# Causal distance attention, multi-head attention and gated channel-mixing layers over eight sequences

A Trainium2 kernel in raw Bass, and a series of changes to it. Each change is traced through the code, then its result is given.

Each of eight images passes through distance attention (`att1`), a gated feed-forward block (`ffn2`), causal attention with 16 heads in four groups (`att3`) and a second feed-forward block (`ffn4`). Every engine runs its own instruction stream, and `schedule` interleaves the attention slots of one image with feed-forward and projection chunks of its neighbours. In a slot PE fills `max_bank` with scores for DVE's row maxima and `exp_bank` with scores for ACT's exponentials, and it accumulates the value products in `o_bank`. The feed-forward blocks reuse `tm`, `pb`, `sq` and the two `side` banks. Counting semaphores order all of this, with wait values computed from the image, group, slot and head.

## The inputs

The reference program's inputs, by name, type and shape:

~~~text
L0_attn_a_x: float32 [8, 1024, 256]
L0_attn_a_wq: float32 [256, 256]
L0_attn_a_bq: float32 [256]
L0_attn_a_wk: float32 [256, 256]
L0_attn_a_bk: float32 [256]
L0_attn_a_wv: float32 [256, 256]
L0_attn_a_bv: float32 [256]
L0_attn_a_wo: float32 [256, 256]
L0_attn_a_bo: float32 [256]
L0_attn_a_w3d: float32 [3, 256]
L0_attn_a_b3d: float32 [3]
L0_attn_b_Wkqv: float32 [16, 256, 48]
L0_attn_b_bkqv: float32 [16, 48]
L0_ffn_W_r: float32 [256, 256]
L0_ffn_W_k: float32 [256, 256]
L0_ffn_W_v: float32 [256, 256]
L0_ffn_mu_r: float32 [256]
L0_ffn_mu_k: float32 [256]
~~~

## The kernel

This version passes the check below. Parts that the changes do not touch are left out, as marked.

~~~python
from contextlib import ExitStack
import concourse.bass as bass
from concourse import mybir
F32 = mybir.dt.float32
BF16 = mybir.dt.bfloat16
ALU = mybir.AluOpType
ACT = mybir.ActivationFunctionType
AX = mybir.AxisListType
P = 128
B, S, C = 8, 1024, 256
H, HD = 16, 16
NT = S // P
NC = C // P
HALF = S // 2
TPH = HALF // P
GH = 4
NG = H // GH
H8 = P // HD
NHT = H // H8
EPS = 1e-5
SCALE = HD ** -0.5
TINY = 1e-30
LOWEST = -3.0e38
VC = C + 4
POS, ONE = C, C + 3
VW = HD + 1
HI, MID, LO = 0, 1, 2
K_SLOTS = (HI, MID, LO, HI, MID, HI)
Q_SLOTS = (HI, HI, HI, MID, MID, LO)
KROWS = HD * len(K_SLOTS)
SROWS = KROWS + 2
MAX_BANKS, EXP_BANKS = 3, 2
STACKS = 3
STACK_OF = (0, 1, 2, 0)
STACK_LOADS = (2, 1, 1)
STACK_NTH = (0, 0, 0, 1)
N_STACK_DMA = 9
KEY_PIECES = [(kt, P * kt, HALF) for kt in range(TPH)] + \
             [(kt, max(HALF, P * kt), S) for kt in range(NT)]
DIAGONAL = [q0 == P * kt for kt, q0, _ in KEY_PIECES]
NTH_DIAGONAL = [sum(DIAGONAL[:m]) for m in range(len(KEY_PIECES))]
QUERY_PIECES = [(i, 0, P * (i + 1)) for i in range(TPH)] + \
               [(i, 0, HALF) for i in range(TPH, NT)] + \
               [(i, HALF, P * (i + 1)) for i in range(TPH, NT)]
NP = len(KEY_PIECES)
assert NP == len(QUERY_PIECES) == 12
LEAD = NP + 2
SLOTS = NG * NP + LEAD + 3
DENSE = 2 * LEAD
BACK = 2 * (LEAD + (NG - 1) * NP + 6) + 1
P1_AT = [sum(S - P * j for j in range(kt)) for kt in range(NT)]
P1_COLS = sum(S - P * j for j in range(NT))
def bass_hybrid(nc, x, wq, bq, wk, bk, wv, bv, wo, bo, w3d, b3d, wkqv, bkqv, w_r, w_k, w_v,
                mu_r, mu_k, out):
    parts_dram = nc.dram_tensor("parts_dram", [B, 2, NHT, 3, HD, H8, S], BF16, kind="Internal").ap()
    nc.disable_value_cache = True
    with ExitStack() as ctx:
        def sb(name, shape, dt=F32):
            return ctx.enter_context(nc.sbuf_tensor(name, shape, dt))
        def psum(name):
            return ctx.enter_context(nc.psum_tensor(name, [P, HALF], F32))
        def sem(name):
            return ctx.enter_context(nc.semaphore(name))
        side = [psum(f"side{k}") for k in range(2)]
        max_bank = [psum(f"max_bank{k}") for k in range(MAX_BANKS)]
        exp_bank = [psum(f"exp_bank{k}") for k in range(EXP_BANKS)]
        o_bank = psum("o_bank")
        ident = sb("ident", [P, P])
        identb = sb("identb", [P, P], BF16)
        mask = sb("mask", [P, HALF])
        wvp = sb("wvp", [P, NC, C + 3])
        bias_vp = sb("bias_vp", [P, C + 3])
        wrT = sb("wrT", [P, NC, C])
        wkT = sb("wkT", [P, NC, C])
        wvT = sb("wvT", [P, NC, C])
        wkq = sb("wkq", [P, NC, 2, NHT, HD, H8])
        wv3 = sb("wv3", [P, NC, H, HD])
        bv3 = sb("bv3", [P, H, HD])
        cols = sb("cols", [P, 10])
        BV, MUR, MUK, BKQ = 0, 2, 4, 6
        xa = sb("xa", [P, NT, C])
        xb = sb("xb", [P, NT, C])
        xha = sb("xha", [P, TPH, C])
        xhb = sb("xhb", [P, TPH, C])
        xta = sb("xta", [P, NC, S])
        xtb = sb("xtb", [P, NC, 1 + S])
        st = sb("st", [P, TPH, 6])
        mv = sb("mv", [P, TPH, 2])
        var_eps = sb("var_eps", [P, TPH])
        rstd = sb("rstd", [P, TPH])
        minus_half = sb("minus_half", [P, TPH])
        vp = sb("vp", [P, NT, VC])
        neg_pos = sb("neg_pos", [P, NT, 3])
        pb = sb("pb", [P, 3, S])
        sq = sb("sq", [P, 2, 3, HALF])
        p1 = sb("p1", [P, P1_COLS])
        rinv1 = sb("rinv1", [P, NT])
        xr, xk, ka = (pb[:, k, :].rearrange("p (c n) -> p c n", c=NC) for k in range(3))
        kr = sq[:, 0, 0:2, :]
        th = sq[:, 1, 0:2, :].rearrange("p a (b c) -> p (a b) c", c=C)
        tm = sb("tm", [P, TPH, C])
        diff = tm[:, :, :].rearrange("p a b -> p (a b)").rearrange("p (c n) -> p c n", c=NC)
        x32 = sb("x32", [P, 2, HALF])
        parts = sb("parts", [P, 2, 3, HALF], BF16)
        v3 = sb("v3", [P, NT, H, VW])
        ks = [sb(f"ks{r}", [SROWS, GH, S], BF16) for r in range(STACKS)]
        qs = [sb(f"qs{r}", [SROWS, GH, S], BF16) for r in range(STACKS)]
        piece_max = sb("piece_max", [P, GH, NP])
        neg_max = sb("neg_max", [P, 2, GH, NT], BF16)
        neg_maxT = sb("neg_maxT", [GH * NT, 2, P], BF16)
        pt = sb("pt", [P, 2, GH, HALF])
        ot = sb("ot", [P, 2, HALF])
        rsum = sb("rsum", [P, TPH, GH])
        on = sb("on", [P, TPH, GH, HD])
# ... lines 115 to 121 left out
        bkq_row = rows[:, 3 * C + H * 48:3 * C + H * 48 + 2 * C].rearrange(
            "p (q t d h) -> p q t d h", q=2, t=NHT, d=HD)
        bo_all = tm[:, 0, :]
        bv_wide = tm[:, 1, :].rearrange("p (a n) -> p a n", a=NC)
        raw_loaded, rows_loaded, cleared, consts_ready, rows_ready, bv_spread, weights_ready = (
            sem(n) for n in ("raw_loaded", "rows_loaded", "cleared", "consts_ready", "rows_ready",
# ... lines 128 to 132 left out
        STAGES = ("att1", "ffn2", "proj3", "ffn4")
# ... lines 134 to 143 left out
        FF = ("ffn2", "ffn4")
# ... lines 145 to 165 left out
        def summed_after(p):
            return [t for t in range(NT) if (t if t < TPH else TPH + t) == p - 2]
        def normaliser(s, src, dst, n, ready):
            dve = nc.vector
            def statistics(h):
# ... lines 171 to 189 left out
            return statistics, apply
        def dve_normalise(s, src, dst, n, ready):
            statistics, apply = normaliser(s, src, dst, n, ready)
            statistics(0)
# ... lines 194 to 200 left out
            yield
        def dve_att1(n):
            dve = nc.vector
            def loaded(h):
                dve.wait_ge(x_loaded[h], 16 * n + 16)
            def values(t):
                dve.wait_ge(v1_full, 8 * n + t + 1)
                dve.tensor_tensor(vp[:, t, 0:C + 3], side[t % 2][:, 0:C + 3], bias_vp[:, :],
                                  ALU.add).then_inc(vp_ready, 1)
            def negate(h):
                dve.wait_ge(vp_ready, 8 * n + TPH * (h + 1))
                dve.tensor_scalar(neg_pos[:, TPH * h:TPH * (h + 1), :],
                                  vp[:, TPH * h:TPH * (h + 1), POS:POS + 3], -1.0, None,
                                  ALU.mult).then_inc(neg_ready, 1)
            def distance(p):
                kt, q0, q1 = KEY_PIECES[p]
                w = q1 - q0
                dve.wait_ge(sum_ready, NP * n + p + 1)
                dve.wait_ge(third_ready, NP * n + p + 1)
                dve.scalar_tensor_tensor(out=sq[:, p % 2, 0, 0:w], in0=sq[:, p % 2, 0, 0:w],
                                         scalar=TINY, in1=sq[:, p % 2, 2, 0:w],
                                         op0=ALU.max, op1=ALU.add).then_inc(dist2_ready, 1)
            def residual(t):
                dve.wait_ge(pv1_full, 8 * n + t + 1)
                dve.reciprocal(rinv1[:, t:t + 1], side[t % 2][:, ONE:ONE + 1]).then_inc(rinv_done, 1)
                dve.wait_ge(rinv_done, 8 * n + t + 1)
                dve.scalar_tensor_tensor(out=xa[:, t, :], in0=side[t % 2][:, 0:C],
                                         scalar=rinv1[:, t:t + 1], in1=xa[:, t, :],
                                         op0=ALU.mult, op1=ALU.add).then_inc(x1_done, 1)
            yield from dve_normalise("att1", xa, xha, n, loaded)
            yield
            values(0)
            values(1)
            yield
            values(2)
            values(3)
            negate(0)
            yield
            values(4)
            values(5)
            yield
            values(6)
            values(7)
            negate(1)
            yield
            yield
            yield
            yield
            for p in range(NP + 2):
                yield
                for t in summed_after(p):
                    residual(t)
                yield
                if p < NP:
                    distance(p)
                yield
        def dve_ffn(s, src, n, half=None):
            dve = nc.vector
            def ready(h):
                if s == "ffn2":
                    dve.wait_ge(x1_done, 8 * n + TPH * (h + 1))
                else:
                    dve.wait_ge(xb_added, 8 * n + 2 * (NG - 1) + h + 1)
            def mix(h):
                before = xtb[:, :, HALF * h:HALF * h + HALF]
                for dst, mu, done in ((xk, MUK, xk_ready), (xr, MUR, xr_ready)):
                    if h == 1:
                        dve.wait_ge((k_full if dst is xk else r_full)[s], 4 * n + 2)
                    for c in range(NC):
                        if dst is xk:
                            dve.wait_ge(diff_done[s], 4 * n + 2 * h + c + 1)
                        last = dve.scalar_tensor_tensor(
                            out=dst[:, c, :], in0=diff[:, c, :], scalar=cols[:, mu + c:mu + c + 1],
                            in1=before[:, c, :], op0=ALU.mult, op1=ALU.add)
                    last.then_inc(done[s], 1)
            def gate(h, j):
                if j == 0:
                    dve.wait_ge(xr_ready[s], 2 * n + (h + 1 if half is not None else 2))
                    if h == 1:
                        dve.wait_ge(x_added[s], 2 * n + 1)
                dve.wait_ge(th_ready[s], 4 * n + 2 * h + j + 1)
                dve.wait_ge(v_full[s], 4 * n + 2 * h + j + 1)
                dve.tensor_tensor(tm[:, 2 * j:2 * j + 2, :], th[:, 2 * j:2 * j + 2, :],
                                  side[j][:, :].rearrange("p (t c) -> p t c", c=C),
                                  ALU.mult).then_inc(tm_ready[s], 1)
            if half is not None:
                statistics, apply = normaliser(s, src, xhb, n, ready)
                statistics(half)
                yield
                apply(half)
                yield
                yield
                mix(half)
                yield
                for _ in range(4):
                    yield
                gate(half, 0)
                yield
                gate(half, 1)
                yield
                yield
                return
            yield from dve_normalise(s, src, xhb, n, ready)
            mix(0)
            yield
            for _ in range(4):
                yield
            mix(1)
            gate(0, 0)
            yield
            gate(0, 1)
            yield
            for _ in range(4):
                yield
            gate(1, 0)
            yield
            gate(1, 1)
            yield
        def dve_proj3(n):
            dve = nc.vector
            def ready(h):
                dve.wait_ge(x_added["ffn2"], 2 * n + h + 1)
            def split(j):
                r = j % 2
                if j >= 2:
                    dve.wait_ge(part_stored[r], 64 * n + 16 * (j // 2))
                else:
                    dve.wait_ge(part_stored[r], 64 * n)
                dve.wait_ge(x32_ready, 8 * n + j + 1)
                dve.tensor_copy(parts[:, r, HI, :], x32[:, r, :]).then_inc(hi_done, 1)
                dve.wait_ge(hi_done, 8 * n + j + 1)
                dve.tensor_tensor(x32[:, r, :], x32[:, r, :], parts[:, r, HI, :],
                                  ALU.subtract).then_inc(rest_done, 1)
                dve.wait_ge(rest_done, 8 * n + j + 1)
                dve.tensor_copy(parts[:, r, MID, :], x32[:, r, :]).then_inc(mid_done, 1)
            yield from dve_normalise("proj3", xa, xha, n, ready)
            yield
            yield
            for j in range(8):
                split(j)
                yield
            yield
        def dve_values3(n):
# ... lines 344 to 351 left out
            yield
        def act_transposed(s, dst, off, n, h):
            for c in range(NC):
                nc.scalar.wait_ge(tr_full[s], 4 * n + 2 * h + c + 1)
                nc.scalar.activation(dst[:, c, off + HALF * h:off + HALF * (h + 1)], side[c][:, :],
                                     ACT.Copy).then_inc(xt_ready[s], 1)
        def act_att1(n):
            act = nc.scalar
# ... lines 360 to 364 left out
            def square(p, c):
# ... lines 366 to 369 left out
                if c == 0:
                    act.wait_ge(neg_ready, 2 * n + kt // TPH + 1)
                    act.wait_ge(pb_ready, 6 * n + (3 if q1 <= HALF else 6))
                    act.wait_ge(p1_exp, NP * n + max(0, p - 1))
                mm = act.activation(sq[:, p % 2, c, 0:w], pb[:, c, q0:q1], ACT.Square,
                                    bias=neg_pos[:, kt, c:c + 1])
# ... lines 376 to 379 left out
            def transform(p, k):
# ... lines 381 to 392 left out
                else:
                    if p == 0:
                        act.wait_ge(pv1_full, 8 * n)
                    act.wait_ge(dist_done, NP * n + p + 1)
                    act.activation(p1[:, at:at + w], d, ACT.Exp, scale=-SCALE).then_inc(p1_exp, 1)
            yield
            yield
# ... lines 400 to 416 left out
            for p in range(NP + 2):
# ... lines 418 to 425 left out
                yield
        def act_ffn(s, n, half=None):
            act = nc.scalar
            def relu_k(h, j):
                act.wait_ge(k_full[s], 4 * n + 2 * h + j + 1)
                if h == 1:
                    act.wait_ge(ka_ready[s], 4 * n + j + 1)
                act.activation(kr[:, j, :], side[j][:, :], ACT.Relu).then_inc(kr_ready[s], 1)
            def sigmoid(h, j, k):
                job = 4 * n + 2 * h + j + 1
                r = th[:, 2 * j:2 * j + 2, :]
                if k == 0:
                    if h == 1:
                        act.wait_ge(tm_ready[s], 4 * n + j + 1)
                    act.wait_ge(r_full[s], job)
                    act.activation(r, side[j][:, :].rearrange("p (t c) -> p t c", c=C),
                                   ACT.Exp, scale=-1.0).then_inc(rexp_done[s], 1)
# ... lines 443 to 472 left out
        def act_proj3(n):
# ... lines 474 to 481 left out
            for j in range(8):
# ... lines 483 to 488 left out
                act.activation(x32[:, j % 2, :], side[j % 2][:, :], ACT.Identity,
                               bias=cols[:, BKQ + 2 * kq + ht:BKQ + 2 * kq + ht + 1]).then_inc(x32_ready, 1)
                yield
            yield
# ... lines 493 to 497 left out
        def pool_att1(n):
            pool = nc.gpsimd
            def select(p):
                kt, q0, _ = KEY_PIECES[p]
                if not DIAGONAL[p]:
                    return
                block = p1[:, P1_AT[kt]:P1_AT[kt] + P]
                pool.wait_ge(p1_exp, NP * n + p + 1).then_inc(p1_seen, 1)
# ... lines 506 to 514 left out
                    select(p - 2)
                yield
                if p < NP:
                    w = KEY_PIECES[p][2] - KEY_PIECES[p][1]
                    pool.wait_ge(sq_ready, NP * n + p + 1)
                    pool.tensor_tensor(sq[:, p % 2, 0, 0:w], sq[:, p % 2, 0, 0:w],
                                       sq[:, p % 2, 1, 0:w], ALU.add).then_inc(sum_ready, 1)
                yield
                yield
        def pool_ffn(s, src, n, half=None):
            pool = nc.gpsimd
            def difference(h):
                if h == 1:
                    pool.wait_ge(xr_ready[s], 2 * n + 1)
                    if half is not None:
                        pool.wait_ge(x_added[s], 2 * n + 1)
                for c in range(NC):
                    pool.wait_ge(xt_ready[s], 4 * n + 2 * h + c + 1)
                    pool.tensor_tensor(diff[:, c, :], xtb[:, c, 1 + HALF * h:1 + HALF * (h + 1)],
                                       xtb[:, c, HALF * h:HALF * (h + 1)],
                                       ALU.subtract).then_inc(diff_done[s], 1)
            def square_k(h, j):
                pool.wait_ge(kr_ready[s], 4 * n + 2 * h + j + 1)
                pool.tensor_tensor(ka[:, j, :], kr[:, j, :], kr[:, j, :],
                                   ALU.mult).then_inc(ka_ready[s], 1)
            def add(h):
                pool.wait_ge(tm_ready[s], 4 * n + 2 * h + 2)
                x_half = src[:, TPH * h:TPH * (h + 1), :]
                pool.tensor_tensor(x_half, x_half, tm[:, :, :], ALU.add).then_inc(x_added[s], 1)
            if half is not None:
                pool_rstd(s, n, half)
                yield
                yield
                difference(half)
                yield
                yield
                yield
                square_k(half, 0)
                yield
                square_k(half, 1)
                yield
                yield
                yield
                yield
                add(half)
                yield
                return
            pool_rstd(s, n, 0)
            yield
# ... lines 564 to 588 left out
        def pool_proj3(n):
# ... lines 590 to 597 left out
            for j in range(8):
                nc.gpsimd.wait_ge(mid_done, 8 * n + j + 1)
                nc.gpsimd.tensor_tensor(parts[:, j % 2, LO, :], x32[:, j % 2, :], parts[:, j % 2, MID, :],
                                        ALU.subtract).then_inc(lo_done, 1)
                yield
            yield
# ... lines 604 to 628 left out
        def sp_copy(n, h):
            nc.sync.wait_ge(x_added["ffn2"], 2 * n + h + 1)
            if not (isinstance(n, int) and n == 0):
                nc.sync.wait_ge(out_stored[h], 16 * n)
            nc.sync.dma_start(xb[:, TPH * h:TPH * (h + 1), :], xa[:, TPH * h:TPH * (h + 1), :]
                              ).then_inc(xb_copied[h], 16)
        def sp_store(n, h):
            nc.sync.wait_ge(x_added["ffn4"], 2 * n + h + 1)
            nc.sync.dma_start(out_tok[n][:, TPH * h:TPH * (h + 1), :], xb[:, TPH * h:TPH * (h + 1), :]
                              ).then_inc(out_stored[h], 16)
        def sp_stack(n, g):
# ... lines 640 to 643 left out
            elif not (isinstance(n, int) and n == 0):
                nc.sync.wait_ge(s_full, GH * NP * (NG * (n - 1) + (NG if g == 0 else g + 1)))
            for k in range(2):
                nc.sync.wait_ge(part_stored[k], 64 * n + 64)
# ... lines 648 to 659 left out
        def side_job(k, taken, value):
# ... lines 661 to 663 left out
            return side[k]
        def pe_transposed(s, src, n, h):
            nc.tensor.wait_ge(xh_ready[s], 2 * n + h + 1)
            for c in range(NC):
# ... lines 668 to 672 left out
        def pe_att1(n):
            pe = nc.tensor
            def values(t):
                if t % TPH == 0:
                    pe.wait_ge(xt_ready["att1"], 4 * n + 2 * (t // TPH) + 2)
                bank = side_job(t % 2, vp_ready, 8 * n + t + 1)
                for c in range(NC):
# ... lines 680 to 715 left out
            for p in range(NP + 2):
# ... lines 717 to 720 left out
                yield
        def pe_ffn(s, n, half=None):
            pe = nc.tensor
            def keys(h, j):
                pe.wait_ge(xk_ready[s], 2 * n + h + 1)
                bank = side_job(j, kr_ready[s], 4 * n + 2 * h + j + 1)
                for c in range(NC):
                    mm = pe.matmul(bank[:, :], wkT[:, c, P * j:P * (j + 1)], xk[:, c, :],
                                   start=(c == 0), stop=(c == NC - 1))
                mm.then_inc(k_full[s], 1)
            def pair(h, j, lhs, rhs, full, taken):
                bank = side_job(j, taken, 4 * n + 2 * h + j + 1)
# ... lines 733 to 738 left out
            def receptance(h, j):
                pe.wait_ge(xr_ready[s], 2 * n + h + 1)
                pair(h, j, xr, wrT, r_full[s], rexp_done[s])
            def values(h, j):
                pe.wait_ge(ka_ready[s], 4 * n + 2 * h + 2)
                pair(h, j, ka, wvT, v_full[s], tm_ready[s])
# ... lines 745 to 759 left out
        def pe_proj3(n):
# ... lines 761 to 768 left out
            for j in range(8):
                h, kq, ht = j // 4, (j // NHT) % 2, j % NHT
                pe.wait_ge(xt_ready["proj3"], 4 * n + 2 * h + 2)
                bank = side_job(j % 2, x32_ready, 8 * n + j + 1)
                for c in range(NC):
# ... lines 774 to 779 left out
        def pe_values3(n):
            for j in range(4):
                bank = side_job(j % 2, v3_ready, 4 * n + j + 1)
                for t in range(2):
                    at = P * (2 * j + t)
                    for c in range(NC):
                        mm = nc.tensor.matmul(bank[:, C * t:C * (t + 1)], xta[:, c, at:at + P],
                                              wv3[:, c, :, :], start=(c == 0), stop=(c == NC - 1))
                mm.then_inc(v3_full, 1)
            yield
        def negmax_group(t, s):
            g, late = divmod(t - NP, NP)
            return g if s == 1 and late == 0 and 0 <= g < NG else None
        def output_group(t, s, h):
            g, late = divmod(t - LEAD - (NP + 2 if h else TPH + 2), NP)
            return g if s == 0 and late == 0 and 0 <= g < NG else None
        def pe_att3(i, t, s):
            pe = nc.tensor
            heads = range(2 * s, 2 * s + 2)
            e = t - LEAD
            if t < NG * NP and s == 0 and t % NP == 0:
                g = t // NP
                r = STACK_OF[g]
                pe.wait_ge(stack_ready[r], 16 * N_STACK_DMA * (STACK_LOADS[r] * i + STACK_NTH[g] + 1))
            if 0 <= e < NG * NP and s == 0 and e % NP == 0:
                pe.wait_ge(crow_ready, 32 * (NG * i + e // NP + 1))
            for j in heads:
                if t < NG * NP:
                    g, m = divmod(t, NP)
                    tile, k0, k1 = QUERY_PIECES[m]
                    r = STACK_OF[g]
                    k = GH * t + j
                    pe.wait_ge(max_free, GH * NG * NP * i + max(0, k + 1 - MAX_BANKS))
                    pe.matmul(max_bank[k % MAX_BANKS][:, 0:k1 - k0], qs[r][0:KROWS, j, P * tile:P * (tile + 1)],
                              ks[r][0:KROWS, j, k0:k1], start=True, stop=True).then_inc(max_full, 1)
                if 0 <= e < NG * NP:
                    g, m = divmod(e, NP)
                    kt, q0, q1 = KEY_PIECES[m]
                    r = STACK_OF[g]
                    k = GH * e + j
                    pe.wait_ge(exp_done, GH * NG * NP * i + max(0, k + 1 - EXP_BANKS))
                    pe.matmul(exp_bank[k % EXP_BANKS][:, 0:q1 - q0], ks[r][:, j, P * kt:P * (kt + 1)],
                              qs[r][:, j, q0:q1], start=True, stop=True).then_inc(s_full, 1)
            if s == 1 and 1 <= e <= NG * NP:
                g, m = divmod(e - 1, NP)
                kt, q0, q1 = KEY_PIECES[m]
                h = 0 if m < TPH else 1
                pe.wait_ge(exp_done, GH * (NG * NP * i + e))
                if DIAGONAL[m]:
                    pe.wait_ge(sel_done, NG * NT * i + NT * g + NTH_DIAGONAL[m] + 1)
                if kt == 0:
                    pe.wait_ge(ot_ready, 8 * i + 2 * g + h)
                for j in range(GH):
                    mm = pe.matmul(o_bank[32 * j:32 * j + VW, q0 - HALF * h:q1 - HALF * h],
                                   v3[:, kt, GH * g + j, :], pt[:, (e - 1) % 2, j, 0:q1 - q0],
                                   start=(kt == 0), stop=(q1 - q0 == P), skip_group_check=True)
                mm.then_inc(pv_done, 1)
        def pe_rows3(i, t, s):
            pe = nc.tensor
            g = negmax_group(t, s)
            if g is not None:
                pe.wait_ge(negmax_ready, NG * i + g + 1)
                bank = side_job(g % 2, negmaxT_ready, NG * i + g + 1)[:, :].bitcast(BF16)
# ... lines 843 to 846 left out
            for h in range(2):
                g = output_group(t, s, h)
                if g is not None:
                    pe.wait_ge(ot_ready, 8 * i + 2 * g + h + 1)
                    bank = side_job(h, on_ready, 8 * i + 2 * g + h + 1)
# ... lines 852 to 854 left out
        def act_att3(i, t, s):
            act = nc.scalar
            e = t - LEAD
            if 0 <= e < NG * NP:
                m = e % NP
                kt, q0, q1 = KEY_PIECES[m]
                if s == 0:
                    act.wait_ge(pv_done, NG * NP * i + max(0, e - 1))
                for j in range(2 * s, 2 * s + 2):
                    k = GH * e + j
                    act.wait_ge(s_full, GH * NG * NP * i + k + 1)
                    act.activation(pt[:, e % 2, j, 0:q1 - q0], exp_bank[k % EXP_BANKS][:, 0:q1 - q0], ACT.Exp,
                                   scale=SCALE).then_inc(exp_done, 1)
            if s == 1:
                return
            for h, at in ((0, TPH + 1), (1, NP + 1)):
                if e >= at and (e - at) % NP == 0 and (e - at) // NP < NG:
                    g = (e - at) // NP
                    act.wait_ge(pv_done, NG * NP * i + NP * g + (TPH if h == 0 else NP))
                    act.wait_ge(on_full, 8 * i + max(0, 2 * g + h - 1))
                    act.activation(ot[:, h, :], o_bank[:, :], ACT.Copy).then_inc(ot_ready, 1)
        def dve_att3(i, t, s):
            dve = nc.vector
            if t < NG * NP:
                g, m = divmod(t, NP)
                tile, k0, k1 = QUERY_PIECES[m]
                w = k1 - k0
                if m == 0 and s == 0:
                    dve.wait_ge(negmax_ready, NG * i + g)
                for j in range(2 * s, 2 * s + 2):
                    k = GH * t + j
                    dve.wait_ge(max_full, GH * NG * NP * i + k + 1).then_inc(scores_seen, 1)
                    if k1 == P * (tile + 1):
                        dve.tensor_tensor_reduce(max_bank[k % MAX_BANKS][:, 0:w], max_bank[k % MAX_BANKS][:, 0:w],
                                                 mask[:, HALF - w:HALF], 1.0, LOWEST, ALU.add, ALU.max,
                                                 piece_max[:, j, m:m + 1]).then_inc(max_free, 1)
                    else:
                        dve.tensor_reduce(piece_max[:, j, m:m + 1], max_bank[k % MAX_BANKS][:, 0:w], AX.X,
                                          ALU.max).then_inc(max_free, 1)
                if m == NP - 1 and s == 1:
                    base = 2 * (NG * i + g)
                    dve.wait_ge(max_free, GH * (NG * NP * i + t + 1))
                    dve.tensor_tensor(piece_max[:, :, TPH:NT], piece_max[:, :, TPH:NT],
                                      piece_max[:, :, NT:NP], ALU.max).then_inc(c_step, 1)
                    dve.wait_ge(c_step, base + 1)
                    dve.tensor_scalar(neg_max[:, 0, :, :], piece_max[:, :, 0:NT], -1.0, None,
                                      ALU.mult).then_inc(c_step, 1)
                    dve.wait_ge(c_step, base + 2)
                    dve.scalar_tensor_tensor(out=neg_max[:, 1, :, :], in0=piece_max[:, :, 0:NT],
                                             scalar=-1.0, in1=neg_max[:, 0, :, :], op0=ALU.mult,
                                             op1=ALU.subtract).then_inc(negmax_ready, 1)
        def dve_rows3(i, t, s):
            dve = nc.vector
            g = negmax_group(t, s)
            if g is not None:
                dve.wait_ge(negmaxT_full, NG * i + g + 1)
                dve.wait_ge(crow_ready, 32 * (NG * i + g))
# ... lines 912 to 946 left out
        def sp_rows3(i, t, s):
# ... lines 948 to 954 left out
            if t == LEAD + NP and s == 0:
                sp_stack(i, 3)
        def chain(*stages):
            for stage in stages:
                yield from stage
        def run(chunks):
            for _ in chunks:
                pass
        def has_rows(u):
            t, s = divmod(u, 2)
            return negmax_group(t, s) is not None or any(output_group(t, s, h) is not None for h in range(2))
# ... lines 966 to 983 left out
        N_BEFORE = N_ATT1 + N_FFN + N_PROJ3
        N_LAST = 2
        def schedule(eng, att, rows, before, first, ffn4, last, enter=None):
            def attend(i, chunks, front):
                attend_with(att, rows, i, chunks, front, N_HALF_FFN, enter is not None)
            run(before(0))
            run(first(0))
            attend(0, chain(before(1), ffn4(0, 0)), N_BEFORE)
            run(first(1))
            with eng.Fori(0, B - 2) as r:
                if enter:
                    enter(r + 1)
                attend(r + 1, chain(ffn4(r, 1), last(r), before(r + 2), ffn4(r + 1, 0)),
                       N_HALF_FFN + N_LAST + N_BEFORE)
                run(first(r + 2))
            if enter:
                enter(B - 1)
            attend(B - 1, chain(ffn4(B - 2, 1), last(B - 2), ffn4(B - 1, 0)), N_HALF_FFN + N_LAST)
            run(ffn4(B - 1, 1))
            run(last(B - 1))
        def nothing(n):
            yield
        def idle(n):
            for _ in range(N_LAST):
                yield
        def no_ffn(n, half=None):
            for _ in range(N_FFN if half is None else N_HALF_FFN):
                yield
        block = ctx.enter_context(nc.Block())
        @block.sync
        def _(sp):
            for k, w in enumerate((wv, wo, w_r, w_k, w_v)):
                sp.dma_start(raw[:, k, :, :], w.rearrange("(a p) c -> p a c", p=P)).then_inc(raw_loaded, 16)
            sp.dma_start(raw3d, w3d).then_inc(raw_loaded, 16)
            for a in range(NC):
                sp.dma_start(raw_kqv[:, a, :, :],
                             wkqv[:, P * a:P * (a + 1), :].rearrange("h c f -> c h f")).then_inc(raw_loaded, 16)
            for row, v in ((bv_row, bv), (mur_row, mu_r), (muk_row, mu_k)):
                sp.dma_start(row, v.rearrange("(a n) -> a n", a=1)).then_inc(rows_loaded, 16)
            sp.dma_start(rows[:, 3 * C:3 * C + H * 48],
                         bkqv.rearrange("(a h) f -> a (h f)", a=1)).then_inc(rows_loaded, 16)
            sp.dma_start(bo_all, bo.rearrange("(a n) -> a n", a=1).to_broadcast([P, C])).then_inc(rows_loaded, 16)
            sp.dma_start(bias_vp[:, C:C + 3],
                         b3d.rearrange("(a n) -> a n", a=1).to_broadcast([P, 3])).then_inc(rows_loaded, 16)
            sp.dma_start(bv3[:, :, :], bkqv[:, 2 * HD:3 * HD].unsqueeze(0).to_broadcast([P, H, HD])
                         ).then_inc(rows_loaded, 16)
            def before(n):
                return chain(sp_att1(n), no_ffn(n), sp_proj3(n))
            def first(n):
                if isinstance(n, int) and n == 0:
                    for h in range(2):
                        sp_copy(0, h)
                sp_stack(n, 0)
                yield
            def last(n):
                for h in range(2):
                    sp_store(n, h)
                    if not (isinstance(n, int) and n == B - 1):
                        sp_copy(n + 1, h)
                    if not isinstance(n, int):
                        sp_load(n + 2, h)
                for _ in range(N_LAST):
                    yield
            schedule(sp, lambda i, t, s: None, sp_rows3, before, first, no_ffn, last)
            for h in range(2):
                sp.wait_ge(out_stored[h], 16 * B)
        @block.gpsimd
        def _(pool):
            pool.memset(ident[:, :], 0.0).then_inc(cleared, 1)
            pool.memset(identb[:, :], 0.0).then_inc(cleared, 1)
            pool.memset(mask[:, :], 0.0).then_inc(cleared, 1)
            pool.wait_ge(cleared, 3)
            for m in (ident, identb):
                pool.affine_select(out=m[:, :], in_=m[:, :], compare_op=ALU.not_equal, fill=1.0, base=0,
                                   pattern=[[-1, P]], channel_multiplier=1).then_inc(consts_ready, 1)
            tail = mask[:, HALF - P:HALF]
            pool.affine_select(out=tail, in_=tail, compare_op=ALU.is_ge, fill=LOWEST, base=0,
                               pattern=[[-1, P]], channel_multiplier=1).then_inc(consts_ready, 1)
            pool.memset(minus_half[:, :], -0.5).then_inc(consts_ready, 1)
            pool.memset(xtb[:, :, 0:1], 0.0).then_inc(consts_ready, 1)
            pool.memset(vp[:, :, ONE:ONE + 1], 1.0).then_inc(consts_ready, 1)
            pool.memset(v3[:, :, :, HD:VW], 1.0).then_inc(consts_ready, 1)
            pool.wait_ge(consts_ready, 7)
            for r in range(STACKS):
                pool.memset(ks[r][KROWS:SROWS, :, :], 1.0).then_inc(consts_ready, 1)
            def before(n):
                return chain(pool_att1(n), pool_ffn("ffn2", xa, n), pool_proj3(n))
            pool.wait_ge(consts_ready, 7 + STACKS)
            pool.wait_ge(weights_ready, 1)
            schedule(pool, pool_att3, pool_rows3, before, nothing, lambda n, h: pool_ffn("ffn4", xb, n, h), idle)
        @block.scalar
        def _(act):
            def before(n):
                return chain(act_att1(n), act_ffn("ffn2", n), act_proj3(n))
            act.preload_act_table_set("natural_log_exp_and_others")
            act.wait_ge(weights_ready, 1)
            schedule(act, act_att3, lambda i, t, s: None, before, nothing,
                     lambda n, h: act_ffn("ffn4", n, h), idle)
        @block.vector
        def _(dve):
            dve.memset(o_bank[:, :], 0.0)
            dve.wait_ge(raw_loaded, 16 * 8)
            dve.wait_ge(rows_loaded, 16 * 7)
            for q in range(2):
                dve.tensor_copy(bkq_row[:, q, :, :, :],
                                kqv_row[:, :, :, HD * q:HD * (q + 1)].rearrange("p t h d -> p t d h")
                                ).then_inc(rows_ready, 1)
            kqv = raw_kqv.rearrange("p a (t h) f -> p a t h f", t=NHT)
            for a in range(NC):
                for q in range(2):
                    for t in range(NHT):
                        dve.tensor_copy(wkq[:, a, q, t, :, :],
                                        kqv[:, a, t, :, HD * q:HD * (q + 1)].rearrange("p h d -> p d h"))
            dve.tensor_copy(wv3[:, :, :, :], raw_kqv[:, :, :, 2 * HD:3 * HD])
            job = 0
            for dst in (wvp, wrT, wkT, wvT):
                for a in range(NC):
                    dve.wait_ge(setup_full, job + 1)
                    dve.tensor_copy(dst[:, a, 0:C], side[job % 2][:, 0:C]).then_inc(setup_taken, 1)
                    job += 1
            dve.wait_ge(setup_full, job + 1)
            dve.tensor_copy(cols[:, :], side[job % 2][:, 0:10]).then_inc(setup_taken, 1)
            job += 1
            dve.memset(bv_wide, 1.0).then_inc(bv_spread, 1)
            dve.wait_ge(setup_taken, job)
            dve.wait_ge(bv_spread, 1)
            for a in range(NC):
                dve.tensor_scalar(bv_wide[:, a, :], bv_wide[:, a, :], cols[:, BV + a:BV + a + 1], None,
                                  ALU.mult).then_inc(bv_spread, 1)
            dve.wait_ge(setup_full, job + 1)
            dve.tensor_copy(wvp[:, :, C:C + 3],
                            side[job % 2][:, 0:3 * NC].rearrange("p (a k) -> p a k", a=NC)
                            ).then_inc(setup_taken, 1)
            job += 1
            dve.wait_ge(setup_full, job + 1)
            dve.tensor_tensor(bias_vp[:, 0:C], side[job % 2][:, 0:C], bo_all, ALU.add).then_inc(setup_taken, 1)
            job += 1
            dve.wait_ge(setup_full, job + 2)
            for a in range(NC):
                dve.tensor_copy(wvp[:, a, 0:C], side[job % 2][:, 0:C]).then_inc(setup_taken, 1)
                job += 1
            dve.memset(rinv1[:, :], 0.0).then_inc(weights_ready, 1)
            dve.wait_ge(weights_ready, 1)
            dve.wait_ge(consts_ready, 7 + STACKS)
            def before(n):
                return chain(dve_att1(n), dve_ffn("ffn2", xa, n), dve_proj3(n))
            schedule(dve, dve_att3, dve_rows3, before, dve_values3,
                     lambda n, h: dve_ffn("ffn4", xb, n, h), idle)
        @block.tensor
        def _(pe):
            pe.wait_ge(consts_ready, 7 + STACKS)
            pe.wait_ge(raw_loaded, 16 * 8)
            pe.wait_ge(rows_loaded, 16 * 7)
            pe.wait_ge(rows_ready, 2)
            jobs = [0]
            def setup_job():
                jobs[0] += 1
                return side_job((jobs[0] - 1) % 2, setup_taken, jobs[0])
            for k in (1, 2, 3, 4):
                for c in range(NC):
                    bank = setup_job()
                    for a in range(NC):
                        mm = pe.transpose(bank[:, P * a:P * (a + 1)], raw[:, k, a, P * c:P * (c + 1)], ident[:, :])
                    mm.then_inc(setup_full, 1)
            bank = setup_job()
            pieces = [row[:, P * a:P * (a + 1)] for row in (bv_row, mur_row, muk_row) for a in range(NC)]
            pieces += [bkq_row[:, q, t, :, :] for q in range(2) for t in range(NHT)]
            for k, piece in enumerate(pieces):
                mm = pe.matmul(bank[:, k:k + 1], piece, ident[0:1, 0:1], start=True, stop=True)
            mm.then_inc(setup_full, 1)
            bank = setup_job()
            for a in range(NC):
                mm = pe.transpose(bank[:, 3 * a:3 * (a + 1)], raw3d[:, P * a:P * (a + 1)], ident[0:3, 0:3])
            mm.then_inc(setup_full, 1)
            pe.wait_ge(bv_spread, 3)
            bank = setup_job()
            for a in range(NC):
                mm = pe.matmul(bank[:, 0:C], bv_wide[:, a, :], wvp[:, a, 0:C], start=(a == 0), stop=(a == NC - 1))
            mm.then_inc(setup_full, 1)
            for c in range(NC):
                bank = setup_job()
                for a in range(NC):
                    mm = pe.matmul(bank[:, 0:C], raw[:, 0, a, P * c:P * (c + 1)], wvp[:, a, 0:C],
                                   start=(a == 0), stop=(a == NC - 1))
                mm.then_inc(setup_full, 1)
            pe.wait_ge(weights_ready, 1)
            def enter(n):
                for k in range(2):
                    emptied[k] = (v3_ready, 4 * n + 3 + k)
            def before(n):
                return chain(pe_att1(n), pe_ffn("ffn2", n), pe_proj3(n))
            schedule(pe, pe_att3, pe_rows3, before, pe_values3, lambda n, h: pe_ffn("ffn4", n, h), idle, enter)
_INS = ['L0_attn_a_x', 'L0_attn_a_wq', 'L0_attn_a_bq', 'L0_attn_a_wk', 'L0_attn_a_bk', 'L0_attn_a_wv',
# ... lines 1177 to 1179 left out
_OUTS = [((B, S, C), 'float32')]
def kernel(**inputs):
# ... lines 1182 to 1187 left out
    for name in _INS:
        a = _np.ascontiguousarray(inputs[name])
        arrays[f"in_{name}_dram"] = a
        args.append(nc.dram_tensor(f"in_{name}_dram", a.shape, _mybir.dt.from_np(a.dtype), kind="ExternalInput").ap())
    for i, (shape, dtype) in enumerate(_OUTS):
        dt = _mybir.dt.from_np(_np.dtype(dtype))
        args.append(nc.dram_tensor(f"out_{i}_dram", shape, dt, kind="ExternalOutput").ap())
# ... lines 1195 to 1198 left out
~~~

## The check

Each version is built for the chip and then run in the instruction-level simulator with its race detector on. The run must end, and the outputs must be finite and agree with the reference within bounds. A version can fail by a data race (a PSUM bank conflict among them), a semaphore race, a deadlock, NaN or inf, wrong values, a read of memory that it has not written, or a refusal by the build. The simulator fills memory that was never written with NaN and refuses most reads of bytes that still belong to an earlier tile.

## Change 1, to the kernel above

This one passes the check and is taken as given; a later change starts from it.

~~~diff
--- before.py
+++ after.py
@@ -29,7 +29,7 @@
 Q_SLOTS = (HI, HI, HI, MID, MID, LO)
 KROWS = HD * len(K_SLOTS)
 SROWS = KROWS + 2
-MAX_BANKS, EXP_BANKS = 3, 2
+MAX_BANKS, EXP_BANKS = 2, 3
 STACKS = 3
 STACK_OF = (0, 1, 2, 0)
 STACK_LOADS = (2, 1, 1)
@@ -275,9 +275,8 @@
                     last.then_inc(done[s], 1)
             def gate(h, j):
                 if j == 0:
-                    dve.wait_ge(xr_ready[s], 2 * n + (h + 1 if half is not None else 2))
-                    if h == 1:
-                        dve.wait_ge(x_added[s], 2 * n + 1)
+                    mixed = h + 1 if half is not None or h == 1 else 2
+                    dve.wait_ge(xr_ready[s], 2 * n + mixed)
                 dve.wait_ge(th_ready[s], 4 * n + 2 * h + j + 1)
                 dve.wait_ge(v_full[s], 4 * n + 2 * h + j + 1)
                 dve.tensor_tensor(tm[:, 2 * j:2 * j + 2, :], th[:, 2 * j:2 * j + 2, :],
~~~

## Change 2, to the kernel above

This one passes the check and is taken as given; a later change starts from it.

~~~diff
--- before.py
+++ after.py
@@ -29,7 +29,7 @@
 Q_SLOTS = (HI, HI, HI, MID, MID, LO)
 KROWS = HD * len(K_SLOTS)
 SROWS = KROWS + 2
-MAX_BANKS, EXP_BANKS = 3, 2
+MAX_BANKS, EXP_BANKS = 2, 3
 STACKS = 3
 STACK_OF = (0, 1, 2, 0)
 STACK_LOADS = (2, 1, 1)
@@ -865,9 +865,9 @@
                     act.wait_ge(s_full, GH * NG * NP * i + k + 1)
                     act.activation(pt[:, e % 2, j, 0:q1 - q0], exp_bank[k % EXP_BANKS][:, 0:q1 - q0], ACT.Exp,
                                    scale=SCALE).then_inc(exp_done, 1)
-            if s == 1:
+            if s == 0:
                 return
-            for h, at in ((0, TPH + 1), (1, NP + 1)):
+            for h, at in ((0, TPH), (1, NP)):
                 if e >= at and (e - at) % NP == 0 and (e - at) // NP < NG:
                     g = (e - at) // NP
                     act.wait_ge(pv_done, NG * NP * i + NP * g + (TPH if h == 0 else NP))
@@ -885,7 +885,7 @@
                     k = GH * t + j
                     dve.wait_ge(max_full, GH * NG * NP * i + k + 1).then_inc(scores_seen, 1)
                     if k1 == P * (tile + 1):
-                        dve.tensor_tensor_reduce(max_bank[k % MAX_BANKS][:, 0:w], max_bank[k % MAX_BANKS][:, 0:w],
+                        dve.tensor_tensor_reduce(max_bank[k % 2][:, 0:w], max_bank[k % 2][:, 0:w],
                                                  mask[:, HALF - w:HALF], 1.0, LOWEST, ALU.add, ALU.max,
                                                  piece_max[:, j, m:m + 1]).then_inc(max_free, 1)
                     else:
~~~

## Change 3, on top of change 2

This one passes the check and is taken as given; a later change starts from it.

~~~diff
--- before.py
+++ after.py
@@ -29,7 +29,7 @@
 Q_SLOTS = (HI, HI, HI, MID, MID, LO)
 KROWS = HD * len(K_SLOTS)
 SROWS = KROWS + 2
-MAX_BANKS, EXP_BANKS = 2, 3
+EXP_BANKS = 3
 STACKS = 3
 STACK_OF = (0, 1, 2, 0)
 STACK_LOADS = (2, 1, 1)
@@ -62,7 +62,7 @@
         def sem(name):
             return ctx.enter_context(nc.semaphore(name))
         side = [psum(f"side{k}") for k in range(2)]
-        max_bank = [psum(f"max_bank{k}") for k in range(MAX_BANKS)]
+        max_bank = [psum(f"max_bank{k}") for k in range(2)]
         exp_bank = [psum(f"exp_bank{k}") for k in range(EXP_BANKS)]
         o_bank = psum("o_bank")
         ident = sb("ident", [P, P])
@@ -99,7 +99,6 @@
         kr = sq[:, 0, 0:2, :]
         th = sq[:, 1, 0:2, :].rearrange("p a (b c) -> p (a b) c", c=C)
         tm = sb("tm", [P, TPH, C])
-        diff = tm[:, :, :].rearrange("p a b -> p (a b)").rearrange("p (c n) -> p c n", c=NC)
         x32 = sb("x32", [P, 2, HALF])
         parts = sb("parts", [P, 2, 3, HALF], BF16)
         v3 = sb("v3", [P, NT, H, VW])
@@ -254,7 +253,7 @@
                 if p < NP:
                     distance(p)
                 yield
-        def dve_ffn(s, src, n, half=None):
+        def dve_ffn(s, src, n, previous, half=None):
             dve = nc.vector
             def ready(h):
                 if s == "ffn2":
@@ -262,15 +261,14 @@
                 else:
                     dve.wait_ge(xb_added, 8 * n + 2 * (NG - 1) + h + 1)
             def mix(h):
+                dve.wait_ge(diff_done[s], 2 * n + h + 1)
+                if h == 1:
+                    dve.wait_ge(r_full[s], 4 * n + 2)
                 before = xtb[:, :, HALF * h:HALF * h + HALF]
-                for dst, mu, done in ((xk, MUK, xk_ready), (xr, MUR, xr_ready)):
-                    if h == 1:
-                        dve.wait_ge((k_full if dst is xk else r_full)[s], 4 * n + 2)
+                for dst, mu, done in ((xr, MUR, xr_ready), (xk, MUK, xk_ready)):
                     for c in range(NC):
-                        if dst is xk:
-                            dve.wait_ge(diff_done[s], 4 * n + 2 * h + c + 1)
                         last = dve.scalar_tensor_tensor(
-                            out=dst[:, c, :], in0=diff[:, c, :], scalar=cols[:, mu + c:mu + c + 1],
+                            out=dst[:, c, :], in0=xk[:, c, :], scalar=cols[:, mu + c:mu + c + 1],
                             in1=before[:, c, :], op0=ALU.mult, op1=ALU.add)
                     last.then_inc(done[s], 1)
             def gate(h, j):
@@ -524,15 +522,12 @@
         def pool_ffn(s, src, n, half=None):
             pool = nc.gpsimd
             def difference(h):
+                pool.wait_ge(xt_ready[s], 4 * n + 2 * h + 2)
                 if h == 1:
-                    pool.wait_ge(xr_ready[s], 2 * n + 1)
-                    if half is not None:
-                        pool.wait_ge(x_added[s], 2 * n + 1)
-                for c in range(NC):
-                    pool.wait_ge(xt_ready[s], 4 * n + 2 * h + c + 1)
-                    pool.tensor_tensor(diff[:, c, :], xtb[:, c, 1 + HALF * h:1 + HALF * (h + 1)],
-                                       xtb[:, c, HALF * h:HALF * (h + 1)],
-                                       ALU.subtract).then_inc(diff_done[s], 1)
+                    pool.wait_ge(k_full[s], 4 * n + 2)
+                lo = HALF * h
+                pool.tensor_tensor(xk[:, :, :], xtb[:, :, 1 + lo:1 + lo + HALF], xtb[:, :, lo:lo + HALF],
+                                   ALU.subtract).then_inc(diff_done[s], 1)
             def square_k(h, j):
                 pool.wait_ge(kr_ready[s], 4 * n + 2 * h + j + 1)
                 pool.tensor_tensor(ka[:, j, :], kr[:, j, :], kr[:, j, :],
@@ -809,8 +804,8 @@
                     tile, k0, k1 = QUERY_PIECES[m]
                     r = STACK_OF[g]
                     k = GH * t + j
-                    pe.wait_ge(max_free, GH * NG * NP * i + max(0, k + 1 - MAX_BANKS))
-                    pe.matmul(max_bank[k % MAX_BANKS][:, 0:k1 - k0], qs[r][0:KROWS, j, P * tile:P * (tile + 1)],
+                    pe.wait_ge(max_free, GH * NG * NP * i + max(0, k - 1))
+                    pe.matmul(max_bank[k % 2][:, 0:k1 - k0], qs[r][0:KROWS, j, P * tile:P * (tile + 1)],
                               ks[r][0:KROWS, j, k0:k1], start=True, stop=True).then_inc(max_full, 1)
                 if 0 <= e < NG * NP:
                     g, m = divmod(e, NP)
@@ -820,7 +815,7 @@
                     pe.wait_ge(exp_done, GH * NG * NP * i + max(0, k + 1 - EXP_BANKS))
                     pe.matmul(exp_bank[k % EXP_BANKS][:, 0:q1 - q0], ks[r][:, j, P * kt:P * (kt + 1)],
                               qs[r][:, j, q0:q1], start=True, stop=True).then_inc(s_full, 1)
-            if s == 1 and 1 <= e <= NG * NP:
+            if s == 0 and 1 <= e <= NG * NP:
                 g, m = divmod(e - 1, NP)
                 kt, q0, q1 = KEY_PIECES[m]
                 h = 0 if m < TPH else 1
@@ -889,7 +884,7 @@
                                                  mask[:, HALF - w:HALF], 1.0, LOWEST, ALU.add, ALU.max,
                                                  piece_max[:, j, m:m + 1]).then_inc(max_free, 1)
                     else:
-                        dve.tensor_reduce(piece_max[:, j, m:m + 1], max_bank[k % MAX_BANKS][:, 0:w], AX.X,
+                        dve.tensor_reduce(piece_max[:, j, m:m + 1], max_bank[k % 2][:, 0:w], AX.X,
                                           ALU.max).then_inc(max_free, 1)
                 if m == NP - 1 and s == 1:
                     base = 2 * (NG * i + g)
@@ -1125,10 +1120,18 @@
             dve.memset(rinv1[:, :], 0.0).then_inc(weights_ready, 1)
             dve.wait_ge(weights_ready, 1)
             dve.wait_ge(consts_ready, 7 + STACKS)
+            def before_ffn2(n):
+                if isinstance(n, int) and n < 2:
+                    return x_added["ffn2"], 2 * n
+                return x_added["ffn4"], 2 * (n - 1)
+            def before_ffn4(n):
+                if isinstance(n, int) and n == B - 1:
+                    return x_added["ffn4"], 2 * n
+                return x_added["ffn2"], 2 * (n + 2)
             def before(n):
-                return chain(dve_att1(n), dve_ffn("ffn2", xa, n), dve_proj3(n))
+                return chain(dve_att1(n), dve_ffn("ffn2", xa, n, before_ffn2(n)), dve_proj3(n))
             schedule(dve, dve_att3, dve_rows3, before, dve_values3,
-                     lambda n, h: dve_ffn("ffn4", xb, n, h), idle)
+                     lambda n, h: dve_ffn("ffn4", xb, n, before_ffn4(n), h), idle)
         @block.tensor
         def _(pe):
             pe.wait_ge(consts_ready, 7 + STACKS)
~~~

## Change 4, to the kernel above

~~~diff
--- before.py
+++ after.py
@@ -29,7 +29,7 @@
 Q_SLOTS = (HI, HI, HI, MID, MID, LO)
 KROWS = HD * len(K_SLOTS)
 SROWS = KROWS + 2
-MAX_BANKS, EXP_BANKS = 3, 2
+MAX_BANKS, EXP_BANKS = 2, 3
 STACKS = 3
 STACK_OF = (0, 1, 2, 0)
 STACK_LOADS = (2, 1, 1)
~~~

The change moves one PSUM bank from the maximum pass to the exponential pass, so that they hold two and three. Two things are to be checked: whether `pe_att3`'s `max_free` wait holds each matmul until DVE has finished with the `max_bank` it overwrites, and whether the `exp_done` wait and the `exp_bank` index agree between `pe_att3` and `act_att3` at three banks.

With `MAX_BANKS` 2, matmul k waits for `max_free` of 192i + max(0, k - 1). DVE raises `max_free` once for each k, in both the masked and the plain branch, and the Trainium skill's PSUM page gives VectorE a strict FIFO queue. The count k - 1 covers reductions 0 to k - 2, and k - 2 is the previous user of bank k % 2. For k = 6 the count is 5, and reduction 4 was the last on bank 0. At k = 0 the count 192i covers every reduction of the earlier images. Reduction k - 2 lies in the preceding half-slot and waits for its own `max_full` and, at the start of a group, for DVE's own `negmax_ready`. With three banks the second matmul of a half-slot already waited for the first reduction of the preceding one, so PE waits for work that DVE can do.

PE's `exp_done` wait becomes 192i + max(0, k - 2), which covers exponentials 0 to k - 3, and k - 3 is the previous user of bank k % 3. ACT reads `exp_bank[k % EXP_BANKS]` with the same k after `s_full` reaches 192i + k + 1. The tensors still fill 2 + 2 + 3 + 1 = 8 banks of 2 KiB.

Verdict: it passes the check.

Result: the version passed the check.

## Change 5, on top of change 1

~~~diff
--- before.py
+++ after.py
@@ -523,10 +523,6 @@
         def pool_ffn(s, src, n, half=None):
             pool = nc.gpsimd
             def difference(h):
-                if h == 1:
-                    pool.wait_ge(xr_ready[s], 2 * n + 1)
-                    if half is not None:
-                        pool.wait_ge(x_added[s], 2 * n + 1)
                 for c in range(NC):
                     pool.wait_ge(xt_ready[s], 4 * n + 2 * h + c + 1)
                     pool.tensor_tensor(diff[:, c, :], xtb[:, c, 1 + HALF * h:1 + HALF * (h + 1)],
~~~

The change removes the `xr_ready` and `x_added` waits that `difference` in `pool_ffn` makes before the second half. Two things are to be checked: whether `difference(1)` writes `diff` only after both of `mix(0)`'s passes have read it, and whether the writes of `tm` by `difference(1)` and `gate(1, 0)` stay ordered after `add(0)` has read it.

`diff` is a view of `tm`. In `mix(0)` DVE reads it twice: two instructions build `xk` and end with `xk_ready`, then two build `xr` and end with `xr_ready`. What remains before `difference(1)` writes `diff[:, 0, :]` is `xt_ready` of 4n + 3. It counts ACT's copies of PE transposes, and those wait for `xh_ready`, raised by a normalisation that the undivided `dve_ffn` runs before `mix(0)`. A `kr_ready` wait in `square_k(0, j)` leads back through `keys` to `xk_ready`, so it covers the first pass only. `add(0)` cannot help: `gate(0, 0)` waits for `xr_ready` of 2n + 2, so `mix(1)` and `difference(1)` come before it. Pool can therefore overwrite `diff[:, 0, :]` while the `xr` pass has yet to read it.

In the divided form Pool runs `add(0)` before the second half's `pool_rstd`, whose `rstd_ready` leads through DVE's `apply`, `xh_ready`, `tr_full` and `xt_ready` to `difference(1)`, and `add(0)` waits for `tm_ready`, raised after `mix(0)`; `gate(1, 0)` then follows `mix(1)`. The undivided `gate(1, 0)` stands later in DVE's order than `mix(0)`, so the unsynchronised overwrite of `tm` in `ffn2` is met first.

Verdict: it fails with a data race.

Result: the version failed with a data race.

~~~text
RaceCondition: Single-core race (core 0)
WRITE(tm) without proper synchronization with prior op READ(tm) which is DVE instruction #122, but this WRITE is only synchronized with DVE instructions through #121.
Prior Instruction I-7065 : DVE TensorScalarPtr out=[dt.float32@pb_set:[[3072, 128], [1, 512]]] in=[dt.float32@tm_set:[[1024, 128], [1, 512]], dt.float32@cols_set+2:[[10, 128], [1, 1]], dt.float32@xtb_set:[[2050, 128], [1, 512]]] op0=AluOpType.mult reverse0=False op1=AluOpType.add reverse1=False apply_transpose=False is_tensor_scalar_addr=False is_scalar_tensor_tensor=True is_tensor_tensor_scan=False negate_second_output=False 
[cut]
~~~

## Change 6, on top of change 3

~~~diff
--- before.py
+++ after.py
@@ -272,10 +272,10 @@
                             in1=before[:, c, :], op0=ALU.mult, op1=ALU.add)
                     last.then_inc(done[s], 1)
             def gate(h, j):
-                if j == 0:
-                    dve.wait_ge(xr_ready[s], 2 * n + (h + 1 if half is not None else 2))
-                    if h == 1:
-                        dve.wait_ge(x_added[s], 2 * n + 1)
+                if j == 0 and h == 0:
+                    dve.wait_ge(*previous)
+                elif j == 0:
+                    dve.wait_ge(x_added[s], 2 * n + 1)
                 dve.wait_ge(th_ready[s], 4 * n + 2 * h + j + 1)
                 dve.wait_ge(v_full[s], 4 * n + 2 * h + j + 1)
                 dve.tensor_tensor(tm[:, 2 * j:2 * j + 2, :], th[:, 2 * j:2 * j + 2, :],
~~~

The change replaces `gate`'s wait on `xr_ready` with a wait on `previous` for the first half and on `x_added` alone for the second. Two things are to be checked: whether the counts from `before_ffn2` and `before_ffn4` match the last `add` that read `tm` in each place of the schedule, and whether every `x_added` wait can be met without a cycle between DVE and Pool.

In the version it starts from, `difference` writes `xk`, so in the feed-forward blocks only `gate` writes `tm` and only `add` reads it. Each `add` raises its `x_added` by 1, two per image. `ffn2(0)` waits for 0, since the setup's uses of `tm` end before DVE's `weights_ready` wait. `ffn2(1)` follows `ffn2(0)` and waits for 2; `ffn4(0, 0)` follows `ffn2(1)` and waits for 4. In the loop `ffn2(r + 2)` follows `ffn4(r, 1)` and waits for 2(r + 1) on "ffn4"; `ffn4(r + 1, 0)` then waits for 2(r + 3) on "ffn2". `ffn4(7, 0)` waits for 14 on "ffn4". Second halves wait for 2n + 1, which is `add(0)`. Every count above 0 names the last reader.

Pool runs the preceding `add` before this stage's `difference(0)`, and by the Trainium skill's GPSIMD page an instruction completes when all eight cores have finished. `mix(0)` has already waited for that `diff_done`, so `previous` is met when `gate(0, 0)` reaches it. `add(0)` needs `tm_ready` from `gate(0, 1)`, which precedes `gate(1, 0)` on DVE. The dropped `xr_ready` was DVE's own count, and `mix` shares no buffer with `gate`.

Verdict: it passes the check.

Result: the version passed the check.
